# A change to a kernel

A Trainium2 kernel in raw Bass. Each change is traced through the code before it is run; then its result is given, and at the end why.

## The kernel

This version passes the check below. Parts that the changes do not touch are left out, as marked.

~~~python
import concourse.bass as bass
from concourse import mybir
from contextlib import ExitStack
F32 = mybir.dt.float32
F32R = mybir.dt.float32r
ACT = mybir.ActivationFunctionType
ALU = mybir.AluOpType
AX = mybir.AxisListType
P = 128
BANK = 512
HILO = 2
QK_BITES = 4
V_BITES = 4
IT_BITES = 2 * QK_BITES + V_BITES
Q0, Q1, K0, K1 = range(QK_BITES)
BITE_SLOTS = ((1, 2, 3, 5), (1, 2, 3, 5, 6, 7, 9, 10))
def bites_to(pair, of_it):
    return IT_BITES * of_it + (QK_BITES if pair == 0 else IT_BITES)
def v_bites_to(of_it):
    return IT_BITES * of_it + QK_BITES + V_BITES
def wait(eng, sem, value):
    if isinstance(value, int) and value <= 0:
        return
    eng.wait_ge(sem, value)
def wait_then(eng, sem, value, passed):
    wait(eng, sem, value)
    if not isinstance(value, int):
        eng.sem_inc(passed, 1)
def build_constants(nc, ctx):
    ident = ctx.enter_context(nc.sbuf_tensor("ident", [P, P], F32))
    ident_zeroed = ctx.enter_context(nc.semaphore("ident_zeroed"))
# ... lines 32 to 38 stand in the diff
    HP = TILES
    CH = BANK // P
    PAIR_T = 2 * TILES
    IT_T = 2 * PAIR_T
    ITS = B * H // 4
    PER_BATCH = H // 4
    NT = ITS * IT_T
    PAIRS = 2 * ITS
    SCALE = E ** -0.5
    CHUNKS = NT // CH
    T_PAIRS = TILES // 2
    GROUPS = B * T_PAIRS
# ... lines 51 to 76 stand in the diff
        v_st = sb("v_st", [P, 3, HP, 2, HILO, E], F32R)
        probs = sb("probs", [P, 2, N])
        pT_hi = sb("pT_hi", [P, 2, HP, BANK], F32R)
        pT_lo = sb("pT_lo", [P, 2, HP, BANK], F32R)
        oT = sb("oT", [P, 2, BANK])
        o_sum = sb("o_sum", [P, CH, E])
# ... lines 83 to 86 left out
        scores = [ctx.enter_context(nc.psum_tensor(f"scores{i}", [P, N], F32)) for i in range(2)]
        pT_ps = [ctx.enter_context(nc.psum_tensor(f"pT_ps{i}", [P, CH, P], F32)) for i in range(2)]
        av_ps = ctx.enter_context(nc.psum_tensor("av_ps", [P, BANK], F32))
        misc_ps = ctx.enter_context(nc.psum_tensor("misc_ps", [P, BANK], F32))
# ... lines 91 to 116 left out
        qk_laid = sem("qk_laid")
# ... lines 118 to 129 left out
        o_stored = sem("o_stored")
        bite_ready = sem("bite_ready")
        bite_hi_done = sem("bite_hi_done")
        bite_lo_done = sem("bite_lo_done")
# ... lines 134 to 144 left out
        def exists(it, tt, ahead=0):
# ... lines 146 to 156 left out
        def _(sp):
# ... lines 158 to 170 left out
            def move_v(it):
                wait_then(sp, bite_lo_done, v_bites_to(it), const[3])
# ... lines 173 to 175 left out
            def load_xT(batch):
                sp.dma_start(xT[:, :, :, :].rearrange("p a k n -> p (a k n)").bitcast(F32),
                             xT_parts[bass.ds(batch, 1)].rearrange("b p a k n -> p (b a k n)")
                             ).then_inc(xT_loaded, 16)
# ... lines 180 to 190 stand in the diff
            def store_o(g, par, batch, head):
                wait_then(sp, o_done, 4 * (g + 1), const[3])
                sp.dma_start(o_dram[bass.ds(batch, 1), :, bass.ds(head * E, 2 * E)]
                             .rearrange("b (t p) n -> p (b t) n", p=P), o_out[:, par]).then_inc(o_stored, 16)
            def step(it, s):
# ... lines 196 to 202 left out
                if not (isinstance(it, int) and g == 0):
                    if s == 0:
                        prev = it - 1
# ... lines 206 to 212 left out
                if s == 0 and not final:
                    wait_then(sp, bite_ready, bites_to(1, it), const[3])
                    load_xT(nxt // PER_BATCH)
            def store_xT(b):
                sp.wait_ge(xT_low_done, T_PAIRS * (b + 1))
                for part in range(HILO):
                    sp.dma_start(xT_parts[b, :, part], xT_place(b)[part].bitcast(F32)).then_inc(xT_stored[b], 16)
            def load_x(b):
                wait(sp, x_transposed, T_PAIRS * (b - 1))
                sp.dma_start(x_tok[b % 2], x[b].rearrange("(t p) d -> p t d", p=P)).then_inc(x_in[b], 16)
            load_x(0)
            load_w(0, 0)
            load_wv(0, 0)
# ... lines 226 to 232 stand in the diff
            for b in range(B):
                sp.wait_ge(xT_stored[b], 16 * HILO)
            for s in range(2):
                step(0, s)
            with sp.Fori(1, ITS - 1) as it:
                for s in range(2):
# ... lines 239 to 244 stand in the diff
        def _(pool):
            def split_w(g, read):
                wait(pool, w_loaded, 4 * 16 * (g + 1))
                wait_then(pool, bite_ready, read, const[3])
                pool.tensor_copy(w_hi[:, :, :, :], w_raw[:, :, :, :]).then_inc(w_split_hi, 1)
                wait(pool, w_split_hi, g + 1)
                pool.tensor_tensor(w_lo[:, :, :, :], w_raw[:, :, :, :], w_hi[:, :, :, :].bitcast(F32),
                                   ALU.subtract).then_inc(w_split, 1)
            def split_wv(it):
                wait(pool, wv_loaded, 2 * 16 * (it + 1))
                wait_then(pool, bite_ready, v_bites_to(it - 1), const[3])
# ... lines 256 to 268 left out
            split_wv(0)
            split_w(1, bites_to(0, 0))
# ... lines 271 to 276 stand in the diff
                wait(pe, fold_read, folds)
                wait(pe, bite_lo_done, bites)
            def bite(g, k, of_it, bank):
                if k < QK_BITES:
# ... lines 281 to 283 left out
                    for n, (w, part) in enumerate(((w_hi, 0), (w_lo, 0), (w_hi, 1))):
                        for kc in range(KC):
                            last = pe.matmul(bank[:, :], w[:, i, kc, :], xT[:, part, kc, cols],
# ... lines 287 to 382 left out
        def _(act):
# ... lines 384 to 394 left out
            def exp(it, tt):
                T = it * IT_T + tt
                wait(act, max_ready, T + 1)
                wait(act, pT_ready, 2 * (T - 1))
                act.activation(probs[:, tt % 2, :], scores[tt % 2][:, :], ACT.Exp,
                               bias=neg_max[:, tt % 4:tt % 4 + 1],
                               accum_out=row_sum[:, tt % IT_T:tt % IT_T + 1]).then_inc(probs_ready, 1)
            def slot(it, tt):
                T = it * IT_T + tt
                pair, u = divmod(tt, PAIR_T)
                first = isinstance(it, int) and it == 0
# ... lines 406 to 408 left out
                if tt % CH == 0 and (not first or tt >= 2 * CH) and exists(it, tt, -2 * CH):
                    c = it * (IT_T // CH) + tt // CH - 2
# ... lines 411 to 416 stand in the diff
                    c = it * (IT_T // CH) + tt // CH
                    if tt % CH == 0:
                        wait(act, av_ready, c - 1)
                    for half in range(2):
                        wait(act, pT_ready, 2 * T + half + 1)
                        act.activation(pT_hi[:, (tt // CH) % 2, half * CH:(half + 1) * CH,
                                             (tt % CH) * P:(tt % CH + 1) * P],
                                       pT_ps[half][:, :, :], ACT.Copy).then_inc(pT_hi_done, 1)
# ... lines 425 to 435 left out
        def _(dve):
# ... lines 437 to 452 left out
            def slot(it, tt):
# ... lines 454 to 479 left out
                if exists(it, tt):
                    if first and tt in (0, CH):
                        dve.wait_ge(xT_stored[1 + tt // CH], 16 * HILO)
                    for half in range(2):
# ... lines 484 to 486 left out
                        dve.tensor_tensor(pT_lo[where], pT_ps[half][:, :, :], pT_hi[where].bitcast(F32),
                                          ALU.subtract).then_inc(pT_lo_done, 1)
            for kind, n in FIRST_WORK:
                if kind == "bite":
                    bite_lo(n, n, FIRST_BANKS[n % 2])
                else:
                    b, i = divmod(n, T_PAIRS)
                    cols = slice(i * 2 * P, (i + 1) * 2 * P)
                    dve.wait_ge(xT_high_done, n + 1)
                    dve.tensor_tensor(xT_place(b)[1][:, :, cols], xT_ps[n % 2],
                                      xT_place(b)[0][:, :, cols].bitcast(F32), ALU.subtract).then_inc(xT_low_done, 1)
# ... lines 498 to 504 stand in the diff
    S = ctx_in.shape[1]
    RATE = conv_w.shape[0]
    TILES = B * N // P
    TB = N // P
    HALF = N // 2
    TC = (S - RATE) // RATE + 1
    KC = D // P
    EX = Wg.shape[1]
    CAP = N // EX
    HT = HALF // P
    CT, CP = divmod(HALF - TC, P)
# ... lines 516 to 528 stand in the diff
            return ctx.enter_context(nc.sbuf_tensor(name, shape, dt))
        def psum(name, shape):
# ... lines 531 to 544 stand in the diff
        root = sb("root1", [P, 2])
        scale = sb("scale1", [P, 2])
        cw = sb("cw", [P, RATE, KC, D])
        wg = sb("wg", [P, KC, EX])
        old_T = sb("old_T", [P, RATE, KC, P])
# ... lines 550 to 554 left out
        before = sb("before", [P, P])
# ... lines 556 to 578 left out
        inside = sb("inside", [P, TB, EX])
        kept = sb("kept", [P, TB, EX])
        row = sb("row", [P, TB])
        send_to = sb("send_to", [P, TILES], mybir.dt.uint32)
        oT_ps = [psum(f"oT_ps{i}", [P, CC, P]) for i in range(2)]
        y_ps = [psum(f"y1_ps{i}", [P, D]) for i in range(2)]
# ... lines 585 to 598 stand in the diff
        oT_hi_done = sem("oT_hi_done")
        oT_lo_done = sem("oT_lo_done")
        y_ready = sem("y1_ready")
        z_done = sem("z1_done")
        stats_done = sem("stats1_done")
        moments_done = sem("moments1_done")
        root_done = sem("root1_done")
        scale_done = sem("scale1_done")
        x1_done = sem("x1_done")
        weights_in = sem("weights_in")
        moved = [sem(f"moved{b}") for b in range(B)]
# ... lines 610 to 612 left out
        old_placed = sem("old_placed")
        comp_ready = sem("comp_ready")
        sum_done = sem("sum_done")
        comp_added = sem("comp_added")
# ... lines 617 to 627 left out
        count_read = sem("count_read")
# ... lines 629 to 632 left out
        x1_b = x1[:, :, :].rearrange("p (b t) d -> p b t d", b=B)
        x2_b = x2[:, :, 0:D].rearrange("p (b t) d -> p b t d", b=B)
        MOVES = 4
        NEW = 3
        CONSTS = 8
        def stages(s):
# ... lines 639 to 659 stand in the diff
                sp.dma_start(x2_b[CP:P, b, CT, :], conv_b.rearrange("(a n) -> a n", a=1).broadcast_to([TC, D])
# ... lines 661 to 671 stand in the diff
                                         ((slice(0, P - SM), HT, TB - 1), (slice(SM, P), HT + 1)),
                                         ((slice(P - SM, P), HT, TB - 2), (slice(0, SM), HT + 2))):
# ... lines 674 to 688 stand in the diff
                pool.wait_ge(x_in[b], 16)
                pool.tensor_tensor(x1_b[:, b], x1_b[:, b], bias, ALU.add).then_inc(xb_done, 1)
                if b == 0:
                    pool.memset(old_T[:, :, :, :], 0.0).then_inc(old_cleared, 1)
# ... lines 693 to 698 left out
                    pool.memset(x2[:, :, GATE + 1:], 0.0).then_inc(consts_set, 1)
# ... lines 700 to 704 left out
                                       compare_op=ALU.is_gt, fill=0.0, base=0, pattern=[[1, EX], [-1, EX]],
                                       channel_multiplier=0).then_inc(consts_set, 1)
# ... lines 707 to 714 stand in the diff
                            out=xe_dram[:, :], out_offset=bass.IndirectOffsetOnAxis(ap=send_to[:, t:t + 1], axis=0),
                            in_=x2[:, t, :], in_offset=None).then_inc(sent, 16)
            pool.wait_ge(sent, 16 * TILES)
        @block.tensor
        def _(pe):
            def transposes(b, k):
                if k == OLD:
                    pe.wait_ge(x1_done, TB * b + HT + 2)
                    wait(pe, x2T_done, TB // 2 * b)
                    for kc in range(KC):
                        for t in range(2):
                            last = pe.transpose(old_ps[:, kc, t * P:(t + 1) * P],
                                                x1_b[:, b, HT + t, kc * P:(kc + 1) * P], ident[:, :])
                    last.then_inc(old_ready, 1)
# ... lines 729 to 742 stand in the diff
                        for kc in range(KC):
                            last = pe.transpose(wide_ps[:, t, kc, :],
                                                x2_b[:, b, 2 * i + t, kc * P:(kc + 1) * P], ident[:, :])
                    last.then_inc(x2T_ready, 1)
            def products(b, k):
# ... lines 748 to 754 stand in the diff
                                             start=(kc == 0), stop=(kc == KC - 1))
                    last.then_inc(logits_ready, 1)
                if k == GATES:
# ... lines 758 to 763 left out
            for s in range(SLOTS):
                if s < TILES:
# ... lines 766 to 793 stand in the diff
                    act.wait_ge(moments2_done, TB * (b + 1))
                    act.activation(root2[:, :], moments2[:, :, 1], ACT.Sqrt, bias=eps[:, :]).then_inc(root2_done, 1)
                i = k - X2T
                if 0 <= i < TB // 2:
# ... lines 798 to 800 left out
                    act.activation(x2T[:, :, :, :], wide_ps[:, :, :, :], ACT.Copy).then_inc(x2T_done, 1)
                if k == GATES:
                    act.wait_ge(shifted, b + 1)
                    act.activation(gates[:, :, :], logits[:, :, :], ACT.Exp).then_inc(exp_done, 1)
# ... lines 805 to 817 stand in the diff
        def _(dve):
            steps = [0]
# ... lines 820 to 827 left out
            def place_old(b):
# ... lines 829 to 831 left out
                for kc in range(KC):
                    last = dve.tensor_copy(old_T[:, :, kc, CP:P],
# ... lines 834 to 847 stand in the diff
                    dve.bn_aggr(moments2[:, t, :], stats2[:, t, :]).then_inc(moments2_done, 1)
            def norm(b):
                dve.wait_ge(root2_done, b + 1)
                step(dve.reciprocal(scale2[:, :], root2[:, :]))
                for t in range(TB):
                    dve.tensor_scalar(x2_b[:, b, t, :], x2_b[:, b, t, :], moments2[:, t, 0:1],
                                      scale2[:, t:t + 1], ALU.subtract, ALU.mult).then_inc(x2_done, 1)
            def choose(b):
                dve.wait_ge(logits_ready, TB // 2 * (b + 1))
                step(dve.tensor_reduce(top[:, :], logits_ps, AX.X, ALU.max))
                dve.tensor_tensor(logits[:, :, :], logits_ps, spread(top), ALU.subtract).then_inc(shifted, 1)
# ... lines 859 to 875 left out
            def find_rows(b):
# ... lines 877 to 907 left out
                step(dve.tensor_tensor(row[:, :], row[:, :], place[:, :], ALU.add))
                dve.tensor_copy(send_to[:, tiles], row[:, :]).then_inc(rows_ready, 1)
            for s in range(SLOTS):
                for b, k in stages(s):
                    if k == PLACES:
# ... lines 913 to 926 stand in the diff
                        place_old(b)
                    elif k == NORM:
                        norm_stats(b)
                    elif k == NORM + 1:
# ... lines 931 to 949 stand in the diff
    ROWL = xe_dram.shape[1]
    ID, GATE = D, D + 1
    R = B * N // EX
    RT = R // P
    XE_RING = 3
    assert R == BANK
    ident = const[0]
    with ExitStack() as ctx:
        def sb(name, shape, dt=F32):
            return ctx.enter_context(nc.sbuf_tensor(name, shape, dt))
        def sem(name):
# ... lines 961 to 968 stand in the diff
        h = split_pair("h", [P, HC, R])
        y = sb("y", [P, 2, RT, D])
        eps = sb("eps3", [P, 1])
        stats = sb("stats3", [P, 2, RT, 6])
        moments = sb("moments3", [P, 2, RT, 2])
        root = sb("root3", [P, 2, RT])
        scale = sb("scale3", [P, 2, RT])
# ... lines 976 to 985 stand in the diff
        xeT_done = sem("xeT_done")
# ... lines 987 to 990 left out
        y_ready = sem("y_ready")
        z_done = sem("z3_done")
        sent = [sem(f"out_sent{i}") for i in range(2)]
        eps_set = sem("eps3_set")
        stats_done = sem("stats3_done")
        moments_done = sem("moments3_done")
        root_done = sem("root3_done")
        scale_done = sem("scale3_done")
# ... lines 999 to 1007 left out
        def _(sp):
            def load_xe(e):
                wait_sent(sp, e - XE_RING)
                sp.dma_start(xe[:, e % XE_RING], xe_dram[e * R:(e + 1) * R, :].rearrange("(t p) d -> p t d", p=P)
                             ).then_inc(xe_in[e % XE_RING], 16)
            load_xe(0)
# ... lines 1014 to 1036 stand in the diff
                    token = xe[:, e % XE_RING, t, ID:ID + 1].bitcast(mybir.dt.uint32)
# ... lines 1038 to 1046 stand in the diff
                    send(e - 1)
            send(EX - 1)
# ... lines 1049 to 1051 left out
        def _(pe):
            def transpose_rows(e):
                pe.wait_ge(xe_in[e % XE_RING], 16 * (e // XE_RING + 1))
                wait(pe, xeT_done, e)
                for k in range(KC):
                    for t in range(RT):
                        last = pe.transpose(xeT_ps[:, k, t * P:(t + 1) * P], xe[:, e % XE_RING, t, k * P:(k + 1) * P],
# ... lines 1059 to 1061 left out
            for e in range(EX):
# ... lines 1063 to 1074 left out
                pe.wait_ge(w2_split, e + 1)
                wait(pe, z_done, RT * e)
                for chunks in (range(LAST), range(LAST, HC)):
                    pe.wait_ge(h_done, HC * e + chunks[-1] + 1)
                    for t in range(RT):
                        for c in chunks:
                            for i, (a, b) in enumerate(products):
                                last = pe.matmul(y_ps[t][:, :], h[a][:, c, t * P:(t + 1) * P], w2[b][:, c, :],
                                                 start=(c == 0 and i == 0), stop=(c == LAST and i == 2))
                        if chunks[-1] == LAST:
                            last.then_inc(y_ready, 1)
# ... lines 1086 to 1098 stand in the diff
                act.activation(xeT[0][:, :, :], xeT_ps[:, :, :], ACT.Copy).then_inc(xeT_hi_done, 1)
            def take_root(e):
                act.wait_ge(eps_set, 1)
                act.wait_ge(moments_done, RT * (e + 1))
# ... lines 1103 to 1111 stand in the diff
                    act.wait_ge(h_ready, n + 1)
                    wait(act, h_done, n - 1)
# ... lines 1114 to 1123 left out
        def _(dve):
# ... lines 1125 to 1166 left out
def build(nc, x, ctx_in, Wq, Wk, Wv, Wp, bp, conv_w, conv_b, Wg, W1, W2, out):
    B, N, D = x.shape
    H, _, E = Wq.shape
    HID = W1.shape[2]
    TILES = B * N // P
    ROWL = D + 4
    xT_parts = nc.dram_tensor("xT_parts", [B, P, HILO, D // P, N], F32, kind="Internal").ap()
    o_dram = nc.dram_tensor("o_tokens", [B, N, H * E], F32, kind="Internal").ap()
# ... lines 1175 to 1188 stand in the diff
    import numpy as _np
    import concourse.bacc as _bacc
# ... lines 1191 to 1194 left out
    for name in _INS:
        a = _np.ascontiguousarray(inputs[name])
        arrays[f"in_{name}_dram"] = a
        args.append(nc.dram_tensor(f"in_{name}_dram", a.shape, _mybir.dt.from_np(a.dtype), kind="ExternalInput").ap())
    shape = inputs['x'].shape
    args.append(nc.dram_tensor("out_dram", shape, _mybir.dt.float32, kind="ExternalOutput").ap())
# ... lines 1201 to 1203 left out
~~~

## The check

Each version is built for the chip and then run in the instruction-level simulator with its race detector on. The run must end, and the outputs must be finite and agree with the reference within bounds. A version can fail by a data race, a semaphore race, a deadlock, NaN or inf, wrong values, a read of memory that it has not written, or a refusal by the build. The simulator fills memory that was never written with NaN and refuses most reads of bytes that still belong to an earlier tile.

## Change 1, to the kernel above

~~~diff
--- before.py
+++ after.py
@@ -32,7 +32,7 @@
     ident_ready = ctx.enter_context(nc.semaphore("ident_ready"))
     passed = ctx.enter_context(nc.semaphore("passed"))
     return ident, ident_zeroed, ident_ready, passed
-def build_attention(nc, x, xT_parts, Wq, Wk, Wv, o_dram, const):
+def build_attention(nc, x, xT_parts, Wq, Wk, Wv, o_dram, const, xT, qk_hi, qk_lo, early):
     B, _, _, KC, N = xT_parts.shape
     H, D, E = Wq.shape
     TILES = N // P
@@ -51,26 +51,23 @@
     ASM = 12
     assert 2 * E == P and HP == 8 and SCALE == 0.125
     ident, ident_zeroed, ident_ready, _ = const
-    FIRST_WORK = [("x^T", g) for g in range(T_PAIRS)]
-    for k in range(QK_BITES + V_BITES):
-        FIRST_WORK.append(("bite", k))
-        done = T_PAIRS + (GROUPS - T_PAIRS) * max(0, k - 1) // (QK_BITES + V_BITES - 2)
-        upto = T_PAIRS + (GROUPS - T_PAIRS) * k // (QK_BITES + V_BITES - 2)
-        FIRST_WORK += [("x^T", g) for g in range(done, min(upto, GROUPS)) if k > 0]
+    FIRST_WORK = [("x^T", g) for g in range(T_PAIRS)] + [("bite", k) for k in range(QK_BITES)]
+    rest = iter(range(T_PAIRS, GROUPS))
+    FIRST_WORK += [("x^T", next(rest)) for _ in range(T_PAIRS)]
+    for k in range(V_BITES):
+        FIRST_WORK.append(("bite", QK_BITES + k))
+        FIRST_WORK += [("x^T", next(rest)) for _ in range((GROUPS - 2 * T_PAIRS) // V_BITES)]
     with ExitStack() as ctx:
         def sb(name, shape, dt=F32):
             return ctx.enter_context(nc.sbuf_tensor(name, shape, dt))
         def sem(name):
             return ctx.enter_context(nc.semaphore(name))
-        xT = sb("xT", [P, HILO, KC, N], F32R)
         w_raw = sb("w_raw", [P, 2, KC, 2 * E])
         w_hi = sb("w_hi", [P, 2, KC, 2 * E], F32R)
         w_lo = sb("w_lo", [P, 2, KC, 2 * E], F32R)
         wv_raw = sb("wv_raw", [P, KC, 4 * E])
         wv_hi = sb("wv_hi", [P, KC, 4 * E], F32R)
         wv_lo = sb("wv_lo", [P, KC, 4 * E], F32R)
-        qk_hi = sb("qk_hi", [P, 2, N], F32R)
-        qk_lo = sb("qk_lo", [P, 2, N], F32R)
         q_st = sb("q_st", [P, 2, 2, N], F32R)
         k_hh = sb("k_hh", [P, 2, 2, N], F32R)
         k_ll = sb("k_ll", [P, 2, 2, N], F32R)
@@ -180,11 +177,17 @@
             def lay_out(g, par, bites):
                 wait_then(sp, bite_lo_done, bites, const[3])
                 wait(sp, scores_ready, PAIR_T * (g - 1))
+                lay_out_q(par)
+                lay_out_k(par)
+            lo, hi = slice(0, E), slice(E, P)
+            def lay_out_q(par):
                 for h in range(2):
                     rows = slice(h * E, (h + 1) * E)
-                    lo, hi = slice(0, E), slice(E, P)
                     for dst, src in ((q_st[lo, par, h], qk_hi[rows, 0]), (q_st[hi, par, h], qk_lo[rows, 0])):
                         sp.dma_start(dst.bitcast(F32), src.bitcast(F32)).then_inc(qk_laid, 16)
+            def lay_out_k(par):
+                for h in range(2):
+                    rows = slice(h * E, (h + 1) * E)
                     for buf, src in ((k_hh, qk_hi[rows, 1]), (k_ll, qk_lo[rows, 1])):
                         for half in (lo, hi):
                             sp.dma_start(buf[half, par, h].bitcast(F32), src.bitcast(F32)).then_inc(qk_laid, 16)
@@ -226,7 +229,10 @@
             load_x(1)
             load_w(1, 2)
             load_x(2)
-            lay_out(0, 0, bites_to(0, 0))
+            sp.wait_ge(bite_lo_done, K0)
+            lay_out_q(0)
+            sp.wait_ge(bite_lo_done, QK_BITES)
+            lay_out_k(0)
             load_x(3)
             for b in (1, 2, 3, 0):
                 store_xT(b)
@@ -239,6 +245,11 @@
                     step(it, s)
             for s in range(2):
                 step(ITS - 1, s)
+            sp.wait_ge(qk_laid, 16 * ASM * PAIRS)
+            early.load_wp(sp)
+            sp.wait_ge(o_stored, 16 * (PAIRS - 1))
+            early.load_o(sp, 0)
+            early.load_o(sp, 1)
             store_o(PAIRS - 1, 1, B - 1, H - 2)
             sp.wait_ge(o_stored, 16 * PAIRS)
         @block.gpsimd
@@ -271,6 +282,7 @@
             step(0)
             with pool.Fori(1, ITS - 1) as it:
                 step(it)
+            early.split_wp_low(pool)
         @block.tensor
         def _(pe):
             def misc_free(folds, bites):
@@ -411,6 +423,9 @@
                     wait(act, av_ready, c + 1)
                     wait(act, fold_ready, c - 1)
                     act.activation(oT[:, (tt // CH) % 2, :], av_ps[:, :], ACT.Copy).then_inc(oT_done, 1)
+                if isinstance(it, int) and it == ITS - 1 and tt == IT_T - CH:
+                    act.wait_ge(bite_ready, bites_to(1, it))
+                    early.split_wp_high(act)
                 if exists(it, tt, 1):
                     exp(it, tt + 1)
                 if exists(it, tt):
@@ -498,7 +513,56 @@
             maximum(0, 0)
             maximum(0, 1)
             run(dve, slot)
-def build_project_route(nc, o_dram, x, Wp, bp, ctx_in, conv_w, conv_b, Wg, x2, xe_dram, weights, const):
+class ForProjection:
+    RING = 3
+    TILES = 2
+    def __init__(self, nc, ctx, xT, qk_hi, qk_lo, o_dram, Wp):
+        HE, D = Wp.shape
+        CC = HE // P
+        self.o_rows = o_dram.rearrange("b n c -> (b n) c")
+        self.wp_rows = Wp.rearrange("(e c h) n -> h e c n", h=2, c=CC)
+        flat = [xT[:, part].rearrange("p k n -> p (k n)") for part in range(HILO)]
+        self.wp_hi, self.wp_lo = [f.rearrange("p (c d) -> p c d", c=CC) for f in flat]
+        self.wp_raw = (qk_hi[:, :, :].rearrange("p a n -> p (a n)").bitcast(F32)
+                       .rearrange("p (c d) -> p c d", c=CC))
+        self.o_tok = [qk_lo[:, i].bitcast(F32) for i in range(self.TILES)]
+        self.wp_in = ctx.enter_context(nc.semaphore("wp_in"))
+        self.wp_hi_done = ctx.enter_context(nc.semaphore("wp_hi_done"))
+        self.wp_split = ctx.enter_context(nc.semaphore("wp_split"))
+        self.o_in = [ctx.enter_context(nc.semaphore(f"o_in{i}")) for i in range(self.RING)]
+    def load_wp(self, sp):
+        for h in range(2):
+            sp.dma_start(self.wp_raw[h * (P // 2):(h + 1) * (P // 2), :, :], self.wp_rows[h]).then_inc(self.wp_in, 16)
+    def load_o(self, sp, s):
+        sp.dma_start(self.o_tok[s % self.RING], self.o_rows[s * P:(s + 1) * P, :]).then_inc(self.o_in[s % self.RING], 16)
+    def split_wp_high(self, act):
+        act.wait_ge(self.wp_in, 32)
+        act.activation(self.wp_hi, self.wp_raw, ACT.Copy).then_inc(self.wp_hi_done, 1)
+    def split_wp_low(self, pool):
+        pool.wait_ge(self.wp_hi_done, 1)
+        pool.tensor_tensor(self.wp_lo, self.wp_raw, self.wp_hi.bitcast(F32), ALU.subtract).then_inc(self.wp_split, 1)
+class ExpertWeights:
+    def __init__(self, nc, ctx, W1, W2):
+        _, D, HID = W1.shape
+        self.W1, self.W2 = W1, W2
+        shapes = ([P, D // P, HID], [P, HID // P, D])
+        self.raw = [ctx.enter_context(nc.sbuf_tensor(f"w{i + 1}_raw", s, F32)) for i, s in enumerate(shapes)]
+        self.high = [ctx.enter_context(nc.sbuf_tensor(f"w{i + 1}_hi", s, F32R)) for i, s in enumerate(shapes)]
+        self.low = [ctx.enter_context(nc.sbuf_tensor(f"w{i + 1}_lo", s, F32R)) for i, s in enumerate(shapes)]
+        self.loaded = [ctx.enter_context(nc.semaphore(f"w{i + 1}_in")) for i in range(2)]
+        self.high_done = [ctx.enter_context(nc.semaphore(f"w{i + 1}_hi_done")) for i in range(2)]
+        self.split = [ctx.enter_context(nc.semaphore(f"w{i + 1}_split")) for i in range(2)]
+    def load(self, sp, i, e):
+        W = (self.W1, self.W2)[i]
+        sp.dma_start(self.raw[i][:, :, :], W[e].rearrange("(k p) n -> p k n", p=P)).then_inc(self.loaded[i], 16)
+    def split_high(self, act, i, e):
+        act.wait_ge(self.loaded[i], 16 * (e + 1))
+        act.activation(self.high[i][:, :, :], self.raw[i][:, :, :], ACT.Copy).then_inc(self.high_done[i], 1)
+    def split_low(self, pool, i, e):
+        pool.wait_ge(self.high_done[i], e + 1)
+        pool.tensor_tensor(self.low[i][:, :, :], self.raw[i][:, :, :], self.high[i][:, :, :].bitcast(F32),
+                           ALU.subtract).then_inc(self.split[i], 1)
+def build_project_route(nc, o_dram, x, bp, ctx_in, conv_w, conv_b, Wg, x2, xe_dram, early, weights, const):
     B, N, D = x.shape
     HE = o_dram.shape[2]
     CC = HE // P
@@ -516,13 +580,13 @@
     MT, MP = divmod(N - S, P)
     SC = S - P * (TB - 1 - MT)
     SM = S % P
-    RING = 3
-    STAGES = 12
+    RING = early.RING
+    LAG = 2
+    STAGES = 14
     SLOTS = TILES + STAGES
-    OLD, COMP, NORM, X2T, GATES, PLACES = 1, 2, 3, 5, 9, 10
+    MOVE, OLD, COMP, NORM, X2T, GATES, PLACES = 3, 4, 5, 5, 8, 12, 13
     assert CT == HT - 1 and MT == TB - 2 and CP + TC == P and SC + MP == P and S == P + SM and MP + SM == P
     ident, _, _, _ = const
-    w1_raw, w2_raw, expert_w_in, W1, W2 = weights
     ID, GATE = D, D + 1
     with ExitStack() as ctx:
         def sb(name, shape, dt=F32):
@@ -531,14 +595,12 @@
             return ctx.enter_context(nc.psum_tensor(name, shape, F32))
         def sem(name):
             return ctx.enter_context(nc.semaphore(name))
-        wp_raw = sb("wp_raw", [P, CC, D])
-        wp_hi = sb("wp_hi", [P, CC, D], F32R)
-        wp_lo = sb("wp_lo", [P, CC, D], F32R)
+        wp_hi, wp_lo, wp_split, o_in = early.wp_hi, early.wp_lo, early.wp_split, early.o_in
         bp_all = sb("bp_all", [P, D])
         eps = sb("eps", [P, 1])
-        o_tok = sb("o_tok", [P, RING, HE])
-        oT_hi = sb("oT_hi", [P, 2, CC, P], F32R)
-        oT_lo = sb("oT_lo", [P, 2, CC, P], F32R)
+        o_tok = early.o_tok + [sb("o_tok", [P, HE])[:, :]]
+        oT_hi = sb("oT_hi", [P, LAG + 1, CC, P], F32R)
+        oT_lo = sb("oT_lo", [P, LAG + 1, CC, P], F32R)
         x1 = sb("x1", [P, TILES, D])
         stats = sb("stats1", [P, 2, 6])
         moments = sb("moments1", [P, 2, 2])
@@ -585,14 +647,11 @@
         wide_ps = psum("wide_ps", [P, 2, KC, P])
         thin_ps = psum("thin_ps", [P, BANK])
         old_ps = wide_ps[:, :, :, :].rearrange("p a k n -> p (a k n)").rearrange("p (k n) -> p k n", k=KC)
+        comp_ps = wide_ps[:, 0].rearrange("p k n -> p (k n)")
         logits_ps = thin_ps[:, 0:TB * EX].rearrange("p (t e) -> p t e", t=TB)
         total_ps = thin_ps[:, TB * EX:(TB + 1) * EX]
-        wp_in = sem("wp_in")
         bp_in = sem("bp_in")
         consts_set = sem("consts_set")
-        wp_hi_done = sem("wp_hi_done")
-        wp_split = sem("wp_split")
-        o_in = [sem(f"o_in{i}") for i in range(RING)]
         x_in = [sem(f"x1_x_in{b}") for b in range(B)]
         xb_done = sem("xb_done")
         oT_ready = sem("oT_ready")
@@ -639,21 +698,15 @@
             return [(b, s - TB * (b + 1)) for b in range(B) if 0 <= s - TB * (b + 1) < STAGES]
         @block.sync
         def _(sp):
-            o_rows = o_dram.rearrange("b n c -> (b n) c")
             def load_o(s):
                 wait(sp, oT_ready, s - RING + 1)
-                sp.dma_start(o_tok[:, s % RING, :], o_rows[s * P:(s + 1) * P, :]).then_inc(o_in[s % RING], 16)
-            load_o(0)
-            load_o(1)
-            wp_rows = Wp.rearrange("(e c h) n -> h e c n", h=2, c=CC)
-            for h in range(2):
-                sp.dma_start(wp_raw[h * (P // 2):(h + 1) * (P // 2), :, :], wp_rows[h]).then_inc(wp_in, 16)
+                sp.dma_start(o_tok[s % RING], early.o_rows[s * P:(s + 1) * P, :]).then_inc(o_in[s % RING], 16)
+            load_o(2)
             for b in range(B):
                 sp.dma_start(x1_b[:, b], x[b].rearrange("(t p) d -> p t d", p=P)).then_inc(x_in[b], 16)
                 if b == 0:
                     sp.dma_start(bp_all[:, :], bp.rearrange("(a n) -> a n", a=1).broadcast_to([P, D])
                                  ).then_inc(bp_in, 16)
-                    load_o(2)
             sp.dma_start(cw[:, :, :, :], conv_w.rearrange("r (k p) d -> p r k d", p=P)).then_inc(weights_in, 16)
             sp.dma_start(wg[:, :, :], Wg.rearrange("(k p) e -> p k e", p=P)).then_inc(weights_in, 16)
             for b in range(B):
@@ -661,11 +714,13 @@
                              ).then_inc(new_in[b], 16)
                 sp.dma_start(x2_b[MP:P, b, MT, :], ctx_in[b, 0:SC, :]).then_inc(new_in[b], 16)
                 sp.dma_start(x2_b[:, b, TB - 1, :], ctx_in[b, SC:S, :]).then_inc(new_in[b], 16)
+            for i in range(2):
+                weights.load(sp, i, 0)
             for s in range(SLOTS):
                 if s + RING < TILES:
                     load_o(s + RING)
                 for b, k in stages(s):
-                    if k == COMP:
+                    if k == MOVE:
                         sp.wait_ge(x1_done, TB * (b + 1))
                         for dst, src in (((slice(0, P - TC), 0, HT), (slice(TC, P), 0)),
                                          ((slice(P - TC, P), 0, HT - 1), (slice(0, TC), 1)),
@@ -674,15 +729,10 @@
                             n = dst[2] - dst[1]
                             sp.dma_start(x2_b[dst[0], b, dst[1]:dst[2], :], x1_b[src[0], b, src[1]:src[1] + n, :]
                                          ).then_inc(moved[b], 16)
-            sp.dma_start(w1_raw[:, :, :], W1[0].rearrange("(k p) h -> p k h", p=P)).then_inc(expert_w_in[0], 16)
-            sp.dma_start(w2_raw[:, :, :], W2[0].rearrange("(c p) d -> p c d", p=P)).then_inc(expert_w_in[1], 16)
         @block.gpsimd
         def _(pool):
             pool.memset(eps[:, :], 1e-5).then_inc(consts_set, 1)
             pool.memset(ones[:, :], 1.0).then_inc(consts_set, 1)
-            pool.wait_ge(wp_hi_done, 1)
-            pool.tensor_tensor(wp_lo[:, :, :], wp_raw[:, :, :], wp_hi[:, :, :].bitcast(F32),
-                               ALU.subtract).then_inc(wp_split, 1)
             pool.wait_ge(bp_in, 16)
             bias = bp_all[:, :].rearrange("p (a d) -> p a d", a=1).broadcast_to([P, TB, D])
             for b in range(B):
@@ -707,8 +757,13 @@
             for b in range(B):
                 pool.wait_ge(new_in[b], 16 * NEW)
                 pool.wait_ge(moved[b], 16 * MOVES)
-                pool.tensor_tensor(x2_b[:, b], x2_b[:, b], x1_b[:, b], ALU.add).then_inc(sum_done, 1)
+                for t in range(0, TB, 2):
+                    pool.tensor_tensor(x2_b[:, b, t:t + 2], x2_b[:, b, t:t + 2], x1_b[:, b, t:t + 2], ALU.add
+                                       ).then_inc(sum_done, 1)
                 for c in ([b - 1] if b > 0 else []) + ([b] if b == B - 1 else []):
+                    if c == B - 1:
+                        for i in range(2):
+                            weights.split_low(pool, i, 0)
                     pool.wait_ge(rows_ready, c + 1)
                     for t in range(c * TB, (c + 1) * TB):
                         pool.indirect_dma_start(
@@ -729,14 +784,14 @@
                 if k == COMP:
                     pe.wait_ge(weights_in, 32)
                     pe.wait_ge(old_placed, b + 1)
-                    wait(pe, count_read, b)
                     for r in range(RATE):
                         for kc in range(KC):
-                            last = pe.matmul(thin_ps[:, 0:D], old_T[:, r, kc, :], cw[:, r, kc, :],
+                            last = pe.matmul(comp_ps, old_T[:, r, kc, :], cw[:, r, kc, :],
                                              start=(r == 0 and kc == 0), stop=(r == RATE - 1 and kc == KC - 1))
                     last.then_inc(comp_ready, 1)
                 i = k - X2T
                 if 0 <= i < TB // 2:
+                    pe.wait_ge(comp_added, b + 1)
                     pe.wait_ge(x2_done, TB * b + 2 * i + 2)
                     wait(pe, x2T_done, TB // 2 * b + i)
                     for t in range(2):
@@ -748,7 +803,7 @@
                 i = k - X2T
                 if 0 <= i < TB // 2:
                     pe.wait_ge(x2T_done, TB // 2 * b + i + 1)
-                    pe.wait_ge(comp_added, b + 1)
+                    wait(pe, count_read, b)
                     for t in range(2):
                         for kc in range(KC):
                             last = pe.matmul(logits_ps[:, 2 * i + t, :], x2T[:, t, kc, :], wg[:, kc, :],
@@ -766,28 +821,27 @@
                     pe.wait_ge(o_in[s % RING], 16 * (s // RING + 1))
                     wait(pe, oT_lo_done, s - 1)
                     for c in range(CC):
-                        last = pe.transpose(oT_ps[s % 2][:, c, :], o_tok[:, s % RING, c * P:(c + 1) * P],
+                        last = pe.transpose(oT_ps[s % 2][:, c, :], o_tok[s % RING][:, c * P:(c + 1) * P],
                                             ident[:, :])
                     last.then_inc(oT_ready, 1)
                 for b, k in stages(s):
                     transposes(b, k)
-                if 1 <= s <= TILES:
-                    if s == 1:
+                tile = s - LAG
+                if 0 <= tile < TILES:
+                    if tile == 0:
                         pe.wait_ge(wp_split, 1)
-                    par = (s - 1) % 2
-                    pe.wait_ge(oT_lo_done, s)
-                    wait(pe, z_done, s - 2)
+                    ring = tile % (LAG + 1)
+                    pe.wait_ge(oT_lo_done, tile + 1)
+                    wait(pe, z_done, tile - 1)
                     for n, (a, w) in enumerate(((oT_hi, wp_hi), (oT_hi, wp_lo), (oT_lo, wp_hi))):
                         for c in range(CC):
-                            last = pe.matmul(y_ps[par][:, :], a[:, par, c, :], w[:, c, :],
+                            last = pe.matmul(y_ps[tile % 2][:, :], a[:, ring, c, :], w[:, c, :],
                                              start=(n == 0 and c == 0), stop=(n == 2 and c == CC - 1))
                     last.then_inc(y_ready, 1)
                 for b, k in stages(s):
                     products(b, k)
         @block.scalar
         def _(act):
-            act.wait_ge(wp_in, 32)
-            act.activation(wp_hi[:, :, :], wp_raw[:, :, :], ACT.Copy).then_inc(wp_hi_done, 1)
             act.wait_ge(consts_set, 1)
             def stage(b, k):
                 if k == NORM:
@@ -805,13 +859,17 @@
             for s in range(SLOTS):
                 if s < TILES:
                     act.wait_ge(oT_ready, s + 1)
-                    wait(act, y_ready, s - 1)
-                    act.activation(oT_hi[:, s % 2], oT_ps[s % 2][:, :, :], ACT.Copy).then_inc(oT_hi_done, 1)
+                    wait(act, y_ready, s - LAG)
+                    act.activation(oT_hi[:, s % (LAG + 1)], oT_ps[s % 2][:, :, :], ACT.Copy).then_inc(oT_hi_done, 1)
                 for b, k in stages(s):
                     stage(b, k)
-                if 1 <= s <= TILES:
-                    par = (s - 1) % 2
-                    act.wait_ge(moments_done, s)
+                if s == TILES + LAG:
+                    for i in range(2):
+                        weights.split_high(act, i, 0)
+                tile = s - LAG
+                if 0 <= tile < TILES:
+                    par = tile % 2
+                    act.wait_ge(moments_done, tile + 1)
                     act.activation(root[:, par:par + 1], moments[:, par, 1:2], ACT.Sqrt,
                                    bias=eps[:, :]).then_inc(root_done, 1)
         @block.vector
@@ -834,14 +892,16 @@
                                            old_ps[:, kc, 0:TC * RATE].rearrange("p (t r) -> p r t", r=RATE))
                 last.then_inc(old_placed, 1)
             def norm_stats(b):
-                dve.wait_ge(sum_done, b + 1)
+                dve.wait_ge(sum_done, TB // 2 * b + CT // 2 + 1)
                 dve.wait_ge(comp_ready, b + 1)
-                dve.tensor_tensor(x2_b[:, b, CT, :], thin_ps[:, 0:D], x2_b[:, b, CT, :], ALU.add
+                dve.tensor_tensor(x2_b[:, b, CT, :], comp_ps, x2_b[:, b, CT, :], ALU.add
                                   ).then_inc(comp_added, 1)
                 wait(dve, x2_done, TB * b)
                 for t in [t for t in range(TB) if t != CT] + [CT]:
                     if t == CT:
                         dve.wait_ge(comp_added, b + 1)
+                    else:
+                        dve.wait_ge(sum_done, TB // 2 * b + t // 2 + 1)
                     dve.bn_stats(stats2[:, t, :], x2_b[:, b, t, :]).then_inc(stats2_done, 1)
                 dve.wait_ge(stats2_done, TB * (b + 1))
                 for t in range(TB):
@@ -913,14 +973,16 @@
                         find_rows(b)
                 if s < TILES:
                     dve.wait_ge(oT_hi_done, s + 1)
-                    dve.tensor_tensor(oT_lo[:, s % 2], oT_ps[s % 2][:, :, :], oT_hi[:, s % 2].bitcast(F32),
+                    ring = s % (LAG + 1)
+                    dve.tensor_tensor(oT_lo[:, ring], oT_ps[s % 2][:, :, :], oT_hi[:, ring].bitcast(F32),
                                       ALU.subtract).then_inc(oT_lo_done, 1)
-                if 2 <= s < TILES + 2:
-                    par = s % 2
-                    dve.wait_ge(root_done, s - 1)
+                tile = s - LAG - 1
+                if 0 <= tile < TILES:
+                    par = tile % 2
+                    dve.wait_ge(root_done, tile + 1)
                     dve.reciprocal(scale[:, par:par + 1], root[:, par:par + 1]).then_inc(scale_done, 1)
-                    dve.wait_ge(scale_done, s - 1)
-                    dve.tensor_scalar(x1[:, s - 2, :], x1[:, s - 2, :], moments[:, par, 0:1],
+                    dve.wait_ge(scale_done, tile + 1)
+                    dve.tensor_scalar(x1[:, tile, :], x1[:, tile, :], moments[:, par, 0:1],
                                       scale[:, par:par + 1], ALU.subtract, ALU.mult).then_inc(x1_done, 1)
                 for b, k in stages(s):
                     if k == OLD:
@@ -931,19 +993,19 @@
                         norm(b)
                     elif k == GATES:
                         choose(b)
-                if 1 <= s <= TILES:
-                    prev = s - 1
-                    par = prev % 2
-                    dve.wait_ge(y_ready, s)
-                    dve.wait_ge(xb_done, prev // TB + 1)
-                    dve.tensor_tensor(x1[:, prev, :], y_ps[par][:, :], x1[:, prev, :], ALU.add).then_inc(z_done, 1)
-                    dve.wait_ge(z_done, s)
-                    dve.bn_stats(stats[:, par, :], x1[:, prev, :]).then_inc(stats_done, 1)
-                    dve.wait_ge(stats_done, s)
-                    wait(dve, x1_done, s - 2)
+                tile = s - LAG
+                if 0 <= tile < TILES:
+                    par = tile % 2
+                    dve.wait_ge(y_ready, tile + 1)
+                    dve.wait_ge(xb_done, tile // TB + 1)
+                    dve.tensor_tensor(x1[:, tile, :], y_ps[par][:, :], x1[:, tile, :], ALU.add).then_inc(z_done, 1)
+                    dve.wait_ge(z_done, tile + 1)
+                    dve.bn_stats(stats[:, par, :], x1[:, tile, :]).then_inc(stats_done, 1)
+                    dve.wait_ge(stats_done, tile + 1)
+                    wait(dve, x1_done, tile - 1)
                     dve.bn_aggr(moments[:, par, :], stats[:, par, :]).then_inc(moments_done, 1)
-def build_experts(nc, W1, W2, w1_raw, w2_raw, w_in, xe_dram, out, const):
-    EX, D, HID = W1.shape
+def build_experts(nc, weights, xe_dram, out, const):
+    EX, D, HID = weights.W1.shape
     B, N, _ = out.shape
     KC = D // P
     HC = HID // P
@@ -961,8 +1023,8 @@
             return ctx.enter_context(nc.semaphore(name))
         def split_pair(name, shape):
             return sb(name + "_hi", shape, F32R), sb(name + "_lo", shape, F32R)
-        w1 = split_pair("w1", [P, KC, HID])
-        w2 = split_pair("w2", [P, HC, D])
+        w1, w2 = zip(weights.high, weights.low)
+        w1_split, w2_split = weights.split
         xe = sb("xe", [P, XE_RING, RT, ROWL])
         xeT = split_pair("xeT", [P, KC, R])
         h_act = sb("h_act", [P, 2, R])
@@ -976,10 +1038,6 @@
         xeT_ps = ctx.enter_context(nc.psum_tensor("xeT_ps", [P, KC, R], F32))
         h_ps = [ctx.enter_context(nc.psum_tensor(f"h_ps{i}", [P, R], F32)) for i in range(2)]
         y_ps = [ctx.enter_context(nc.psum_tensor(f"y_ps{i}", [P, D], F32)) for i in range(RT)]
-        w1_hi_done = sem("w1_hi_done")
-        w1_split = sem("w1_split")
-        w2_hi_done = sem("w2_hi_done")
-        w2_split = sem("w2_split")
         xe_in = [sem(f"xe_in{i}") for i in range(XE_RING)]
         xeT_ready = sem("xeT_ready")
         xeT_hi_done = sem("xeT_hi_done")
@@ -1014,23 +1072,19 @@
             load_xe(1)
             for e in range(1, EX):
                 sp.wait_ge(w1_split, e)
-                sp.dma_start(w1_raw[:, :, :], W1[e].rearrange("(k p) h -> p k h", p=P)).then_inc(w_in[0], 16)
+                weights.load(sp, 0, e)
                 sp.wait_ge(w2_split, e)
-                sp.dma_start(w2_raw[:, :, :], W2[e].rearrange("(c p) d -> p c d", p=P)).then_inc(w_in[1], 16)
+                weights.load(sp, 1, e)
                 if e + 1 < EX:
                     load_xe(e + 1)
         @block.gpsimd
         def _(pool):
             def split_w1(e):
-                pool.wait_ge(w1_hi_done, e + 1)
                 wait(pool, h_ready, HC * e)
-                pool.tensor_tensor(w1[1][:, :, :], w1_raw[:, :, :], w1[0][:, :, :].bitcast(F32),
-                                   ALU.subtract).then_inc(w1_split, 1)
+                weights.split_low(pool, 0, e)
             def split_w2(e):
-                pool.wait_ge(w2_hi_done, e + 1)
                 wait(pool, y_ready, RT * e)
-                pool.tensor_tensor(w2[1][:, :, :], w2_raw[:, :, :], w2[0][:, :, :].bitcast(F32),
-                                   ALU.subtract).then_inc(w2_split, 1)
+                weights.split_low(pool, 1, e)
             def send(e):
                 for t in range(RT):
                     pool.wait_ge(out_done, RT * e + t + 1)
@@ -1038,9 +1092,8 @@
                     pool.indirect_dma_start(out=out_rows, out_offset=bass.IndirectOffsetOnAxis(ap=token, axis=0),
                                             in_=y[:, e % 2, t, :], in_offset=None).then_inc(sent[e % 2], 16)
             for e in range(EX):
-                if e == 0:
-                    split_w1(0)
-                split_w2(e)
+                if e > 0:
+                    split_w2(e)
                 if e + 1 < EX:
                     split_w1(e + 1)
                 if e > 0:
@@ -1086,13 +1139,11 @@
         @block.scalar
         def _(act):
             def split_w1(e):
-                act.wait_ge(w_in[0], 16 * (e + 1))
                 wait(act, h_ready, HC * e)
-                act.activation(w1[0][:, :, :], w1_raw[:, :, :], ACT.Copy).then_inc(w1_hi_done, 1)
+                weights.split_high(act, 0, e)
             def split_w2(e):
-                act.wait_ge(w_in[1], 16 * (e + 1))
                 wait(act, y_ready, RT * e)
-                act.activation(w2[0][:, :, :], w2_raw[:, :, :], ACT.Copy).then_inc(w2_hi_done, 1)
+                weights.split_high(act, 1, e)
             def rows_high(e):
                 act.wait_ge(xeT_ready, e + 1)
                 wait(act, h_ready, HC * e)
@@ -1103,9 +1154,7 @@
                 wait(act, scale_done, e - 1)
                 act.activation(root[:, e % 2, :], moments[:, e % 2, :, 1], ACT.Sqrt, bias=eps[:, :]
                                ).then_inc(root_done, 1)
-            split_w1(0)
             rows_high(0)
-            split_w2(0)
             for e in range(EX):
                 for c in range(HC):
                     n = e * HC + c
@@ -1175,14 +1224,15 @@
     xe_dram = nc.dram_tensor("expert_rows", [B * N, ROWL], F32, kind="Internal").ap()
     with ExitStack() as ctx:
         const = build_constants(nc, ctx)
-        build_attention(nc, x, xT_parts, Wq, Wk, Wv, o_dram, const)
-        x2 = ctx.enter_context(nc.sbuf_tensor("x2", [P, TILES, ROWL], F32))
-        w1_raw = ctx.enter_context(nc.sbuf_tensor("w1_raw", [P, D // P, HID], F32))
-        w2_raw = ctx.enter_context(nc.sbuf_tensor("w2_raw", [P, HID // P, D], F32))
-        w_in = [ctx.enter_context(nc.semaphore(f"expert_w{i}_in")) for i in (1, 2)]
-        build_project_route(nc, o_dram, x, Wp, bp, ctx_in, conv_w, conv_b, Wg, x2, xe_dram,
-                            (w1_raw, w2_raw, w_in, W1, W2), const)
-        build_experts(nc, W1, W2, w1_raw, w2_raw, w_in, xe_dram, out, const)
+        xT = ctx.enter_context(nc.sbuf_tensor("xT", [P, HILO, D // P, N], F32R))
+        qk_hi = ctx.enter_context(nc.sbuf_tensor("qk_hi", [P, 2, N], F32R))
+        qk_lo = ctx.enter_context(nc.sbuf_tensor("qk_lo", [P, 2, N], F32R))
+        early = ForProjection(nc, ctx, xT, qk_hi, qk_lo, o_dram, Wp)
+        build_attention(nc, x, xT_parts, Wq, Wk, Wv, o_dram, const, xT, qk_hi, qk_lo, early)
+        weights = ExpertWeights(nc, ctx, W1, W2)
+        with nc.sbuf_tensor("x2", [P, TILES, ROWL], F32) as x2:
+            build_project_route(nc, o_dram, x, bp, ctx_in, conv_w, conv_b, Wg, x2, xe_dram, early, weights, const)
+        build_experts(nc, weights, xe_dram, out, const)
 _INS = ['x', 'ctx_1024', 'L0_attn_Wq', 'L0_attn_Wk', 'L0_attn_Wv', 'L0_attn_Wp', 'L0_attn_bp',
         'L0_xattn_conv_w', 'L0_xattn_conv_b', 'L0_ffn_Wg', 'L0_ffn_W1', 'L0_ffn_W2']
 def kernel(**inputs):
~~~

### Trace

1. Hunks in order.
- `build_attention` takes `xT, qk_hi, qk_lo, early`; these SBUF tensors leave its scope.
- FIRST_WORK is reordered.
- `lay_out` is split into q and k halves (`qk_laid`).
- The SP prologue waits `bite_lo_done` at K0, then QK_BITES.
- The SP tail adds `load_wp`, `load_o` 0 and 1; Pool's tail adds `split_wp_low`; ACT adds `split_wp_high` at tt = IT_T-CH.
- New classes ForProjection (views over xT, qk_hi, qk_lo; six semaphores) and ExpertWeights (six tensors, six semaphores).
- Projection: LAG 2, oT rings of 3, STAGES 14, new stage numbers, `comp_ps` in the `wide_ps` bank, `sum_done` per tile pair, expert-0 weights loaded and split early.
- Experts: split helpers, expert 0 not split again. `build`: x2 in its own `with`.

2. Shapes. `o_tok` = `qk_lo[:, i]` is N = 1024 wide and must hold HE, so HE = 1024, CC = 8, H = 16. `qk_hi` has 2N = 2048 elements = CC*D, so D = 256 and KC = 2. Each xT part has KC*N = 2048 = 8*256, which matches `wp_hi`. `R == BANK` gives EX = 8 with B = 4. Then ITS = 16, PAIRS = 32, IT_T = 32, TB = 8, TILES = 32, HT = 4, CT = 3.

3. FIRST_WORK: 4 x^T groups, 4 bites, 4 groups, then 4 times (bite, 2 groups): 4+4+8 = 16 = GROUPS, and 8 bites. `rest` holds 12 and yields 4+8 = 12, so no StopIteration. Does SP stall the work? `load_x(2)` needs 4 transposed groups, which precede the bites. The waits for `bite_lo_done` 2 and 4 need bites 0-3, all ahead of batch 1's groups. `load_x(3)` needs 8, batch 1, already loaded. Closed.

4. Is `lay_out_q` too early? Bites 0 and 1 are Q0 and Q1; `sp.wait_ge(bite_lo_done, K0)` waits 2, so both halves of `qk_hi[rows, 0]` and `qk_lo[rows, 0]` exist. K follows at 4. DMAs: q 4, k 8, total 12 = ASM. `lo, hi` is bound before any call.

5. Reuse of qk_hi/qk_lo. `sp.wait_ge(qk_laid, 16 * ASM * PAIRS)` is 6144, the full total of 32 layouts, so partial DMA increments cannot satisfy it. Could a later bite write qk? Bites total 8 before the loop, then 4 in `it`'s pair 0 and 8 in pair 1; `bites_to(1, 15)` = 192, the last pair's QK bites, which precede its layout. The layout waited `bite_lo_done`, so the DVE read of qk_hi is over too.

6. Reuse of xT. ACT waits `bite_ready` 192 before `activation(self.wp_hi, ...)`. `bite_ready` rides the last matmul of a bite and TensorE matmuls complete in program order (the Trainium skill, TensorE page), so no xT read remains. Pool writes part 1 after `wp_hi_done`, hence after the same wait. A `load_xT` in the last iteration is excluded by `not final`, and the last one issued feeds bites already counted.

7. Can ACT at tt = 28 hang on `wp_in` 32? SP must first pass step(15,1). Its store of pair 30 would need `o_done` 4*31 = 124, chunks 0..123; chunk 123 is local chunk 3, while ACT just before the split copies local chunk 28/4-2 = 5. The last layout needs bites up to tt 5. SP's final `store_o` is behind `load_wp`, so it does not gate it. The driver `run` is not printed; SP's printed `step(ITS - 1, s)` and the integer tests in `slot` fit a peeled last trip.

8. `o_stored` 16*31 = 496 is all stores issued by then, so batch 0's rows are in DRAM before `load_o` 0 and 1; the store afterwards writes batch 3. The 16-per-DMA rule of the DMA page is kept since every issued store is waited on. `load_o(2)` comes in the next block, after SP's `o_stored` 512. Slot 0 is reloaded with tile 3 only at `oT_ready` 1.

9. oT ring. ACT writes `oT_hi[s % 3]` after `y_ready >= s-2`: tile s-3 multiplied. s=3: value 1, tile 0. s=31: value 29, tile 28. DVE writes oT_lo after `oT_hi_done`, inheriting that. PE reads tile s-2 after `oT_lo_done` tile+1. y_ps[tile%2] waits `z_done` tile-1, meaning tile-2 was read. Slot 2: PE makes y 0, DVE z 0 and moments 0, ACT root 0; slot 3 normalises tile 0. ACT's wait on slot s moments comes after its oT copy, so no circle.

10. Small rings: `moments[par]` is overwritten after `x1_done` tile-1, that is tile-2 consumed; root tile-2 was waited on by `root_done`. `stats[par]` was read by an aggregate whose `moments_done` led to that `root_done`. `scale[par]` is rewritten one slot after the same `x1_done` wait.

11. Stages. Batch b is at k while b+1 is at k-8. x1 tile 8b+7 is normalised at k = 2; MOVE is 3, OLD 4, COMP 5, X2T 8-11. GATES 12 meets OLD of b+1, PLACES 13 meets COMP and NORM. For b=3, slot 45 is the last of SLOTS = 46. DVE has no COMP arm, so COMP == NORM shadows nothing.

12. The `wide_ps` bank: could the compression collide with transposes or lose partial sums? OLD waits `x2T_done` 4b, so ACT has read the previous batch. COMP waits `old_placed` b+1, so DVE has read old_ps. X2T waits `comp_added` b+1, so DVE has read comp_ps. No other use falls between, so neither a bank collision nor cleared bits (PSUM page) can arise. Logits in `thin_ps` now carry `wait(pe, count_read, b)`, set at PLACES of b-1, slot 8b+13, before slot 8b+16.

13. `sum_done`: 4 per batch. CT = 3 lies in the second pair, wait 4b+2; t waits 4b+t//2+1; t=7 waits 4b+4. The CT tile is read for stats only after `comp_added`. `norm` runs after `root2_done`, after all moments.

14. Pool: iteration b sums b, then sends b-1. DVE at slot 8b+13 does PLACES(b-1) first, then norm_stats(b), whose sum stands earlier on Pool. In the last iteration Pool sends 2 (slot 37), then splits weights from ACT slot 34, then sends 3. The ACT splits need only SP loads issued before SP's slot loop. No circle.

15. Experts: `zip(high, low)` gives (hi, lo) for w1 and w2. Expert 0 has `split` = 1 already; SP waits 1 before loading expert 1. ACT and Pool count `e+1` for e=1: 32 loaded, high_done 2. `h_ready` and `y_ready` waits precede the overwrites. x2 is freed after `pool.wait_ge(sent, 16 * TILES)`.

16. Space: HID is not printed, so the total cannot be formed. With HID = 4D, the large projection items are 32+48+32.5+4+24+32+8+4 KiB, about 185, below the 208 KiB usable. PSUM: oT_ps 4 banks, y 2, wide 1, thin 1, as before. Pool touches only SBUF in the new ops.

17. No fault found. The riskiest access is ACT writing wp_hi over xT during attention, closed by `act.wait_ge(bite_ready, bites_to(1, it))`; next is comp_ps in the transpose bank, closed by `pe.wait_ge(comp_added, b + 1)`. The remaining risk lies in unprinted lines (aliases, `run`) and space. The forecast is a pass.

Verdict before the run: it passes the check (chance of passing: 84 in 100).

### Result

The version passed the check.

## Why change 1 passed

A near version failed with a data race:

~~~text
PsumBankConflict: PSUM bank conflict (core 0): PE WRITE(y1_ps0) and the earlier DVE READ(y1_ps0) both use PSUM bank 4, partitions 0-31, and nothing orders them: the earlier instruction is DVE instruction #2194 and engine PE is only synchronized with DVE instructions through #2193.
Prior Instruction I-7860 : DVE TensorTensor wait:S[xb_done]>=2 out=[dt.float32@x1_set+2560:[[8192, 128], [1, 256]]] in=[dt.float32@y1_ps0_set:[[512, 128], [1, 256]], dt.float32@x1_set+2560:[[8192, 128], [1, 256]]] op=AluOpType.add  update:S[z1_done]++1
[cut]
~~~

From that version to this one:

~~~diff
--- before.py
+++ after.py
@@ -644,10 +644,9 @@
         send_to = sb("send_to", [P, TILES], mybir.dt.uint32)
         oT_ps = [psum(f"oT_ps{i}", [P, CC, P]) for i in range(2)]
-        y_banks = [psum(f"y1_ps{i}", [P, BANK]) for i in range(2)]
-        y_ps = [bank[:, 0:D] for bank in y_banks]
-        comp_ps = y_banks[0][:, D:2 * D]
+        y_ps = [psum(f"y1_ps{i}", [P, D]) for i in range(2)]
         wide_ps = psum("wide_ps", [P, 2, KC, P])
         thin_ps = psum("thin_ps", [P, BANK])
         old_ps = wide_ps[:, :, :, :].rearrange("p a k n -> p (a k n)").rearrange("p (k n) -> p k n", k=KC)
+        comp_ps = wide_ps[:, 0].rearrange("p k n -> p (k n)")
         logits_ps = thin_ps[:, 0:TB * EX].rearrange("p (t e) -> p t e", t=TB)
         total_ps = thin_ps[:, TB * EX:(TB + 1) * EX]
@@ -786,5 +785,4 @@
                     pe.wait_ge(weights_in, 32)
                     pe.wait_ge(old_placed, b + 1)
-                    wait(pe, comp_added, b)
                     for r in range(RATE):
                         for kc in range(KC):
@@ -794,4 +792,5 @@
                 i = k - X2T
                 if 0 <= i < TB // 2:
+                    pe.wait_ge(comp_added, b + 1)
                     pe.wait_ge(x2_done, TB * b + 2 * i + 2)
                     wait(pe, x2T_done, TB // 2 * b + i)
@@ -837,5 +836,5 @@
                     for n, (a, w) in enumerate(((oT_hi, wp_hi), (oT_hi, wp_lo), (oT_lo, wp_hi))):
                         for c in range(CC):
-                            last = pe.matmul(y_ps[tile % 2], a[:, ring, c, :], w[:, c, :],
+                            last = pe.matmul(y_ps[tile % 2][:, :], a[:, ring, c, :], w[:, c, :],
                                              start=(n == 0 and c == 0), stop=(n == 2 and c == CC - 1))
                     last.then_inc(y_ready, 1)
@@ -1000,5 +999,5 @@
                     dve.wait_ge(y_ready, tile + 1)
                     dve.wait_ge(xb_done, tile // TB + 1)
-                    dve.tensor_tensor(x1[:, tile, :], y_ps[par], x1[:, tile, :], ALU.add).then_inc(z_done, 1)
+                    dve.tensor_tensor(x1[:, tile, :], y_ps[par][:, :], x1[:, tile, :], ALU.add).then_inc(z_done, 1)
                     dve.wait_ge(z_done, tile + 1)
                     dve.bn_stats(stats[:, par, :], x1[:, tile, :]).then_inc(stats_done, 1)
~~~

The easiest place to break is the new home of the compression sum: `comp_ps = wide_ps[:, 0]...` shares one bank with `old_ps` and the x2 transposes. Every handover has a wait:
- OLD waits `x2T_done` 4b.
- The products wait `pe.wait_ge(old_placed, b + 1)`.
- X2T waits `pe.wait_ge(comp_added, b + 1)`.

In the near version `comp_ps` was `y_banks[0][:, D:2 * D]`, the bank of `y_ps[0]`. The message's DVE read is at x1 offset 2560 = 10*256, so tile 10, slot 12. The PE write is batch 0's compression in slot 13, which stands before that slot's projection matmuls: it is the only writer of that bank besides the projection. Its wait on `old_placed` reaches the copies of `place_old(0)`, which DVE issues in slot 12 just before that read, and this fits "only synchronized with DVE instructions through #2193". The latest earlier PE wait on `z_done`, for tile 10, is 9; the read raises it to 11. `wait(pe, comp_added, b)` says nothing of that read, and for the first compression, with b = 0, it returns without waiting. Different columns do not help: the PSUM page of the Trainium skill says engines collide by bank and quadrant, not by address.

The deciding rule is in the message and that page: a PE write needs an order after another engine's read of the same bank. Moving `comp_ps` leaves the y banks to the projection alone, whose own `wait(pe, z_done, tile - 1)` suffices.

The trace in hindsight. The forecast was right. Step 12 decided it: it walks the `wide_ps` bank through `x2T_done`, `old_placed` and `comp_added`; step 9 closes the y banks with `z_done` tile-1. 

Left-out lines or guesses carry part of several steps: for example, step 7 leans on the unprinted `run` and part of `step`, step 12 on where `count_read` is raised, step 16 on HID = 4D. The pass settles those doubts for the simulator: the tail does not hang, and the tensors fit. Behaviour on a chip is not run.

To carry over. When a PSUM result moves into a bank that another accumulation already uses, list every engine's reads of the whole bank and check that the new writer waits on the last of them, even where the columns are disjoint.
